# A change to a kernel

A Trainium2 kernel in raw Bass for eight cores. Each change is traced through the code before it is run; then its result is given, and at the end why.

## The inputs

From the reference program:

~~~python
kernel_name = 'mk_seq_postln_d1_jaxref_2048_ff2b0a'
def setup_inputs(seed: int = 0):
    np.random.seed(seed)
    _w = jnp.asarray
    def _L0_attn_setup():
        import jax, jax.numpy as jnp
        import numpy as np
        H = 16
        KVH = 4
        D = 128
        HID = 2048
        EPS = 1e-06
        GROUPS = H // KVH
        def elu_plus_one(x):
            return jax.nn.elu(x) + 1.0
        def _repeat_kv(x, b, s):
            x = x.reshape(b, s, KVH, 1, D)
            x = jnp.broadcast_to(x, (b, s, KVH, GROUPS, D))
            return x.reshape(b, s, H * D)
        def _split_heads(x, b, s, nh):
            return x.reshape(b, s, nh, D).transpose(0, 2, 1, 3)
        key = jax.random.key(seed)
        ks = jax.random.split(key, 8)
        s = 0.02
        return {'hidden_states': jax.random.normal(ks[0], (2, 4096, HID), jnp.float32), 'Wq': jax.random.normal(ks[1], (H * D, HID), jnp.float32) * s, 'bq': jnp.zeros((H * D,), jnp.float32), 'Wk': jax.random.normal(ks[2], (KVH * D, HID), jnp.float32) * s, 'bk': jnp.zeros((KVH * D,), jnp.float32), 'Wv': jax.random.normal(ks[3], (KVH * D, HID), jnp.float32) * s, 'bv': jnp.zeros((KVH * D,), jnp.float32), 'Wo': jax.random.normal(ks[4], (HID, H * D), jnp.float32) * s}
    _L0_attn_in = _L0_attn_setup()
    def _L0_ffn_setup():
        import jax, jax.numpy as jnp
        import numpy as np
        D_MODEL = 2048
        D_FF = 8192
        def absmean_quant(w):
            scale = jnp.mean(jnp.abs(w))
            mask = (jnp.abs(w) >= scale * 0.7).astype(w.dtype)
            return jnp.sign(w) * mask
        key = jax.random.key(seed)
        k_x, k_w1, k_w2 = jax.random.split(key, 3)
        x = jax.random.normal(k_x, (4, 4096, D_MODEL), dtype=jnp.float32)
        w1 = jax.random.normal(k_w1, (D_FF, D_MODEL), dtype=jnp.float32)
        b1 = jnp.zeros((D_FF,), dtype=jnp.float32)
        w2 = jax.random.normal(k_w2, (D_MODEL, D_FF), dtype=jnp.float32)
        b2 = jnp.zeros((D_MODEL,), dtype=jnp.float32)
        return {'x': x, 'w1': w1, 'b1': b1, 'w2': w2, 'b2': b2}
    _L0_ffn_in = _L0_ffn_setup()
    _d = {
        "L0_attn_hidden_states": _L0_attn_in["hidden_states"],
        "L0_attn_Wq": _L0_attn_in["Wq"],
        "L0_attn_bq": _L0_attn_in["bq"],
        "L0_attn_Wk": _L0_attn_in["Wk"],
        "L0_attn_bk": _L0_attn_in["bk"],
        "L0_attn_Wv": _L0_attn_in["Wv"],
        "L0_attn_bv": _L0_attn_in["bv"],
        "L0_attn_Wo": _L0_attn_in["Wo"],
        "L0_ffn_w1": _L0_ffn_in["w1"],
        "L0_ffn_b1": _L0_ffn_in["b1"],
        "L0_ffn_w2": _L0_ffn_in["w2"],
        "L0_ffn_b2": _L0_ffn_in["b2"],
    }
    _x0 = _d["L0_attn_hidden_states"]
    _d["L0_attn_hidden_states"] = jax.random.normal(jax.random.fold_in(jax.random.key(seed), 1), (4, 4096, 2048), dtype=_x0.dtype)
    del _x0
    return _d
~~~

## The kernel

This version passes the check below. Parts that the changes do not touch are left out, as marked.

~~~python
import contextlib
import numpy as np
import concourse.bass as bass
import concourse.mybir as mybir
from concourse.bass_utils import run_bass_kernel_spmd
F32 = mybir.dt.float32
BF16 = mybir.dt.bfloat16
FP8 = mybir.dt.float8e4
AF = mybir.ActivationFunctionType
ALU = mybir.AluOpType
EPS_ATTN = 1e-6
EPS_LN = 1e-5
# ... lines 13 to 16 left out
KB = 1024
# ... lines 18 to 29 left out
NU = 64
# ... lines 31 to 53 left out
WO_BANK = [7, 1, 2, 0]
CL_BANK = [[3, 1, 2, 0], [4, 7, 5, 6], [0, 1, 2, 3], [4, 5, 6, 7]]
F2_BANK = [[4, 5, 6, 7], [0, 1, 2, 3]]
THR1_ITEM = 30
# ... lines 58 to 64 stand in the diff
    es = contextlib.ExitStack()
    def din(name, shape):
        return nc.dram_tensor(name, shape, F32, kind="ExternalInput").ap()
    xb = din("xb", [8, 4, 128, 2048])
    xres = din("xres", [16, 128, 2048])
    wkh = din("wkh", [4, 128, 2048])
# ... lines 71 to 75 left out
    bq = din("bq", [128, 16])
    bk = din("bk", [128, 512])
    bv = din("bv", [128, 512])
    b1 = din("b1", [128, 64])
# ... lines 80 to 95 stand in the diff
    mbf, mbb, mb8 = MB.ap(), MB.bitcast(BF16).ap(), MB.bitcast(FP8).ap()
    mcf, mcb, mc8 = MC.ap(), MC.bitcast(BF16).ap(), MC.bitcast(FP8).ap()
    ident = nc.alloc_sbuf_tensor("ident", [128, 128], BF16).ap()
    kvsb = nc.alloc_sbuf_tensor("kvsb", [128, 512], BF16).ap()
    ksrep = nc.alloc_sbuf_tensor("ksrep", [128, 512], BF16).ap()
    bq_sb = nc.alloc_sbuf_tensor("bq_sb", [128, 16], F32).ap()
    bq1_sb = nc.alloc_sbuf_tensor("bq1_sb", [128, 16], F32).ap()
    b1_sb = nc.alloc_sbuf_tensor("b1_sb", [128, 64], F32).ap()
    stats = nc.alloc_sbuf_tensor("stats", [128, 8 * 24], F32).ap()
# ... lines 105 to 110 stand in the diff
    c_eps_ln = nc.alloc_sbuf_tensor("c_eps_ln", [128, 1], F32).ap()
    PBt = [nc.alloc_psum_tensor(f"PB{i}", [128, 512], F32) for i in range(8)]
    PB = [t.ap() for t in PBt]
# ... lines 114 to 118 left out
    def x_quarter(blk, q):
        base = r3 if blk < 4 else r1
        o = (blk % 4) * 8192 + q * 2048
        return base[:, o:o + 2048]
# ... lines 123 to 126 left out
    def stage(j):
        return maf[:, j * 2048:(j + 1) * 2048] if j < 2 else mbf[:, 0:2048]
# ... lines 129 to 131 left out
    bk1bc, bvbc = mbf[:, 2048:2560], mbf[:, 2560:3072]
# ... lines 133 to 170 left out
    def wo_sb(ic, g):
        base, o = (rw, 0) if g < 2 else (r1, 0)
        o += ic * 1024 + (g % 2) * 512
        return base[:, o:o + 512]
    def wo_pair(half, pr):
        base, o = (rw, 0) if half == 0 else (r1, 0)
# ... lines 177 to 184 left out
    def zt(i):
        return mcf[:, 2048 + (i % 2) * 512: 2048 + (i % 2 + 1) * 512]
    def w2q_sb(s, g, q):
        if s == 0 and g == 0 and q < W2_PRE:
# ... lines 189 to 194 stand in the diff
        o = (j % 2) * 5120 + i * 1024
        return rw8[:, o:o + 1024]
# ... lines 197 to 199 left out
    def xsum(P, i):
        o = (P * 3 + i) * 4096
        return r1[:, o:o + 4096]
    def tq(u, i):
# ... lines 204 to 212 stand in the diff
    def hid(fc, half):
        if half == 0:
            o = (24576 + fc * 512) if fc < 12 else (fc - 12) * 512 if fc < 60 else 30720 + (fc - 60) * 512
            return r1[:, o:o + 512]
        if fc < 32:
            return rw[:, fc * 512:(fc + 1) * 512]
        return r3[:, 16384 + (fc - 32) * 512: 16384 + (fc - 31) * 512]
    def hid_rows(a, b, half):
# ... lines 221 to 229 stand in the diff
        return stats[:, (c % 8) * 24:(c % 8 + 1) * 24]
    def sem(name):
# ... lines 232 to 240 stand in the diff
    d_wq = sems("d_wq", 3)
    d_wo = sems("d_wo", 2)
    d_yi, d_y, d_x1 = sems("d_yi", 3), sems("d_y", 3), sems("d_x1_", 3)
    d_w2s = sems("d_w2s", 2)
# ... lines 245 to 253 stand in the diff
    (v_init, v_kb, v_sk, v_sv, v_kvev, v_m, v_sq, v_at, v_y, v_bn, v_ag, v_x1, v_xb, v_thr,
     v_b, v_w1, v_w2, v_z, v_bz, v_ln, v_lt, v_bs, v_q, v_wk) = [
        sem(n) for n in ("v_init", "v_kb", "v_sk", "v_sv", "v_kvev", "v_m", "v_sq", "v_at", "v_y",
                         "v_bn", "v_ag", "v_x1", "v_xb", "v_thr", "v_b", "v_w1", "v_w2", "v_z",
                         "v_bz", "v_ln", "v_lt", "v_bs", "v_q", "v_wk")]
    a_e, a_abs, a_eq, a_l, a_r, a_x1T, a_ls, a_rs, a_h, a_c, a_ls2, a_rs2 = [
        sem(n) for n in ("a_e", "a_abs", "a_eq", "a_l", "a_r", "a_x1T", "a_ls", "a_rs", "a_h",
                         "a_c", "a_ls2", "a_rs2")]
    p_id, p_b2, p_bs, p_q = [sem(n) for n in ("p_id", "p_b2", "p_bs", "p_q")]
    M1, M4, M5, M6, M7, M2, M3 = range(1, 8)
    def n_m(u, i):
        return 7 * (u - NU_CL) + i
    C1, C4, C5 = 1, 2, 3
    def n_c(u, i):
        return 3 * (u - NU_CL) + i
    VF1, VF2, VH1, VF, VC21, VH2, VC12, VC22 = range(1, 9)
    def n_q(u, i):
        return 8 * (u - NU_CL) + i
# ... lines 272 to 274 left out
    def n_hs(j):
        return 16 * (j + 1)
    Q5, Q1, Q6, Q7, Q2 = range(1, 6)
    def n_qs(j, i):
        return 5 * (j - NU_CL // 2) + i
# ... lines 280 to 299 left out
    def w2_signal(r):
        return d_s7 if r < W2_PRE else (d_st[0], d_st[1], d_mc)[(r - W2_PRE) % 3]
    def w2_load_no(r):
        if r < W2_PRE:
# ... lines 304 to 323 stand in the diff
            e.dma_start(out=stage(w_slot(i)), in_=w_tile(i)).then_inc(d_st[w_slot(i)], 16)
        for i in range(NW_ATT):
            load_w(i)
# ... lines 327 to 365 left out
        for u in range(NU):
# ... lines 367 to 369 left out
            if u + 2 in PRE2_QUAD:
                load_w2(PRE2_QUAD.index(u + 2))
            if 5 + u < NFC and u >= 1:
                load_w1(4 + u)
        load_w1(NFC - 1)
# ... lines 375 to 431 stand in the diff
        e.memset(ident, 1.0).then_inc(p_id)
        e.wait_ge(p_id, 1)
        e.affine_select(ident, ident, pattern=[[-1, 128]], compare_op=ALU.is_equal, fill=0.0,
                        base=0, channel_multiplier=1).then_inc(p_id)
        for blk in range(1, 8):
            for q in range(4):
                e.dma_start(out=x_quarter(blk, q), in_=xb[blk, q]).then_inc(
# ... lines 439 to 470 left out
        def sum_block(j, i):
            a11, a12 = w_half_block(2 * j, 0), w_half_block(2 * j, 1)
            a21, a22 = w_half_block(2 * j + 1, 0), w_half_block(2 * j + 1, 1)
# ... lines 474 to 478 left out
            else:
# ... lines 480 to 483 left out
                e.tensor_tensor(w_sum(j, k), x, y, op, saturate=False).then_inc(p_q)
        for i in (Q5, Q1, Q6, Q7, Q2):
            sum_block(2, i)
        for u in range(NU_CL, NU):
            j, P = u // 2, u % 2
# ... lines 489 to 543 stand in the diff
            e.wait_ge(v_sv, sc + 1)
            for h in range(4):
                ins = e.matmul(PB[4 + h][:, 0:129], sk_sb(sc)[:, h * 128:(h + 1) * 128],
                               sv_sb(sc)[:, h * 129:(h + 1) * 129],
                               start=(sc == 0), stop=(sc == NSC - 1))
            ins.then_inc(t_kv)
        def quarter(blk, q, w, done):
            for c in range(4):
                if q == 0 and w is wv_sb:
                    e.wait_ge(v_kb, 4 * blk + c + 1)
                elif q == 0 and blk == 1:
                    e.wait_ge(v_sv, c + 1)
                for dc in range(4 * q, 4 * q + 4):
                    ins = e.matmul(PB[c], x_oth(blk, dc)[:, c * 128:(c + 1) * 128], w(dc),
# ... lines 558 to 571 stand in the diff
            quarter(0, q, wv_sb, t_v)
        for q in range(4):
            e.wait_ge(d_xq[q], 16)
# ... lines 575 to 578 left out
        for sc in range(8, NSC):
            blk, cc = sc // 4, sc % 4
# ... lines 581 to 689 left out
        for u in range(NU_CL, NU):
# ... lines 691 to 727 left out
            else:
                e.wait_ge(v_q, n_q(u - 1, VH1))
            product(u, M7, w_sum(j, 3), xsum(P, 2))
            if P == 0:
                e.wait_ge(p_q, n_qs(j, Q2))
            if not first:
                e.wait_ge(v_q, n_q(u - 1, VF))
            product(u, M2, w_sum(j, 4), xblk(P, 0, 0))
# ... lines 736 to 787 stand in the diff
        e.memset(c_eps_at, EPS_ATTN).then_inc(v_init)
        e.memset(c_eps_ln, EPS_LN).then_inc(v_init)
# ... lines 790 to 801 stand in the diff
            if 4 <= sc < 8:
                e.wait_ge(v_sk, sc - 3)
            elif sc >= 10:
                e.wait_ge(v_sk, sc - 1)
            e.tensor_tensor(kb1(sc), PB[bank], bk1bc, ALU.add).then_inc(v_kb)
# ... lines 807 to 966 left out
        for P in range(2):
# ... lines 968 to 1004 left out
        def evict_z(s, g, c):
            i = s * 32 + g * 8 + c
            e.wait_ge(t_z, i + 1)
            e.wait_ge(d_zt[i % 2], 16 * (i // 2 + 1))
            e.tensor_tensor(zt(i), PB[F2_BANK[c // 4][c % 4]], zt(i), ALU.add).then_inc(v_z)
            e.wait_ge(v_z, i + 1)
            e.bn_stats(st(c, g), zt(i)).then_inc(v_bz)
        def aggregate(s):
            e.wait_ge(v_bz, 32 * (s + 1))
            e.wait_ge(a_rs, NCH)
            for c in range(8):
                e.bn_aggr(mv[:, 2 * c:2 * c + 2], st_all(c)).then_inc(v_lt)
        for q in range(W2_PRE, 16):
# ... lines 1018 to 1027 stand in the diff
                for q in range(12, 16):
                    tern_w2(g + 1, q)
                for c in range(4):
# ... lines 1031 to 1065 stand in the diff
            e.wait_ge(d_st[j], N_W[i])
            e.activation(stage(j), stage(j), AF.Abs, accum_out=wsum[:, i:i + 1]).then_inc(a_abs)
# ... lines 1068 to 1072 left out
        for sc in range(NSC):
# ... lines 1074 to 1076 left out
            e.activation(ek(sc), kb1(sc), AF.Exp, bias=c_none).then_inc(a_e)
            for i in w_behind_kv(sc):
                abs_tile(i)
        def inverse(m):
# ... lines 1081 to 1083 left out
            else:
                e.wait_ge(v_sk, NSC)
# ... lines 1086 to 1092 stand in the diff
            if n >= 2:
                e.wait_ge(v_sq, n - 1)
            e.activation(eq(n), PB[n % 3], AF.Exp, bias=bq_sb[:, ic:ic + 1]).then_inc(a_eq)
# ... lines 1096 to 1127 left out
        def rstd_all():
            e.wait_ge(v_lt, 8)
            e.wait_ge(v_x1, NCH)
            e.activation(lnv, mv.rearrange("p (c two) -> p c two", two=2)[:, :, 1], AF.Ln,
                         bias=c_eps_ln).then_inc(a_ls2)
            e.wait_ge(a_ls2, 1)
            e.activation(rstd, lnv, AF.Exp, scale=-0.5).then_inc(a_rs2)
        def load_x1r(s, g, c):
            i = s * 32 + g * 8 + c
            if i == 0:
                for j in range(3):
                    e.wait_ge(d_x1[j], 16 * (6 if j == 0 else 5))
                e.wait_ge(v_thr, N_THR[2])
            if i >= 2:
                e.wait_ge(d_zs[i % 2], n_zst(i - 2))
                e.wait_ge(v_bz, i - 1)
            e.dma_start(out=zt(i), in_=x1s[s * 8 + c, :, g * 512:(g + 1) * 512]).then_inc(d_zt[i % 2], 16)
# ... lines 1145 to 1161 stand in the diff
                gelu(u, th, par, PB[CL_BANK[u][o]])
                if o % 2 == 1:
# ... lines 1164 to 1173 left out
        for u in range(NU_CL, NU):
# ... lines 1175 to 1192 left out
            e.wait_ge(v_q, n_q(u, VF))
            gelu(u, 0, 0, tq(u, 3))
            e.wait_ge(v_q, n_q(u, VC21))
            gelu(u, 0, 1, tq(u, 1))
        store_hid(NU - 1, 0)
        e.wait_ge(v_q, n_q(NU - 1, VC12))
        gelu(NU - 1, 1, 0, tq(NU - 1, 2))
# ... lines 1200 to 1236 stand in the diff
        block.vector(vector_program)
        block.scalar(scalar_program)
# ... lines 1239 to 1265 left out
        b, half = c // 2, c % 2
# ... lines 1267 to 1280 left out
        b, half = c // 2, c % 2
        outp[b, half * 2048:(half + 1) * 2048, :] = res.results[c]["out"]
    return outp
~~~

## The check

Each version is built for the chip and then run in the instruction-level simulator with its race detector on. The run must end, and the outputs must be finite and agree with the reference within bounds. A version can fail by a data race, a semaphore race, a deadlock, NaN or inf, wrong values, a read of memory that it has not written, or a refusal by the build. The simulator fills memory that was never written with NaN and refuses most reads of bytes that still belong to an earlier tile.

## Change 1, to the kernel above

~~~diff
--- before.py
+++ after.py
@@ -58,7 +58,9 @@
 W1_PRE = 4
 PRE_ITEM = [48, 52, 56, 60]
 PRE2_QUAD = [40, 43, 46, 49, 52, 55, 58]
-LN_FIRST = 4
+NV = 8
+NSUM = 16
+SUM_MC = 20
 W2_PRE = 7
 def build_nc():
     nc = bass.Bass("TRN2", target_bir_lowering=False)
@@ -80,16 +82,18 @@
     b2 = din("b2", [128, 2048])
     out = nc.dram_tensor("out", [2048, 2048], F32, kind="ExternalOutput").ap()
     x1s = nc.dram_tensor("x1s", [16, 128, 2048], F32, kind="Internal").ap()
-    hd = nc.dram_tensor("hd", [2, 2, 128, 64 * 512], BF16, kind="Internal").ap()
+    hd = nc.dram_tensor("hd", [2, 128, 64 * 512], BF16, kind="Internal").ap()
+    hdc = nc.dram_tensor("hdc", [2, 4, 128, 64 * 128], BF16, kind="Internal").ap()
+    w2s = nc.dram_tensor("w2s", [2, 5, 128, 32 * 512], FP8, kind="Internal").ap()
     zs = nc.dram_tensor("zs", [16, 128, 2048], F32, kind="Internal").ap()
-    w2qd = nc.dram_tensor("w2qd", [4, 128, 64 * 512], FP8, kind="Internal").ap()
+    w2qd = nc.dram_tensor("w2qd", [4, 128, 64 * 256], BF16, kind="Internal").ap()
     R1 = nc.alloc_sbuf_tensor("R1", [128, 32768], BF16)
     R3 = nc.alloc_sbuf_tensor("R3", [128, 32768], BF16)
     RW = nc.alloc_sbuf_tensor("RW", [128, 16384], BF16)
     MA = nc.alloc_sbuf_tensor("MA", [128, 4096], F32)
     MB = nc.alloc_sbuf_tensor("MB", [128, 4096], F32)
     MC = nc.alloc_sbuf_tensor("MC", [128, 3072], F32)
-    r1, r1f = R1.ap(), R1.bitcast(F32).ap()
+    r1, r1f, r18 = R1.ap(), R1.bitcast(F32).ap(), R1.bitcast(FP8).ap()
     r3, r3f, r38 = R3.ap(), R3.bitcast(F32).ap(), R3.bitcast(FP8).ap()
     rw, rwf, rw8 = RW.ap(), RW.bitcast(F32).ap(), RW.bitcast(FP8).ap()
     maf, mab = MA.ap(), MA.bitcast(BF16).ap()
@@ -105,6 +109,9 @@
     mv = nc.alloc_sbuf_tensor("mv", [128, 16], F32).ap()
     lnv = nc.alloc_sbuf_tensor("lnv", [128, 8], F32).ap()
     rstd = nc.alloc_sbuf_tensor("rstd", [128, 8], F32).ap()
+    mv2 = nc.alloc_sbuf_tensor("mv2", [128, 16], F32).ap()
+    lnv2 = nc.alloc_sbuf_tensor("lnv2", [128, 8], F32).ap()
+    rstd2 = nc.alloc_sbuf_tensor("rstd2", [128, 8], F32).ap()
     thr = nc.alloc_sbuf_tensor("thr", [128, 8], F32).ap()
     c_none = nc.alloc_sbuf_tensor("c_none", [128, 1], F32).ap()
     c_eps_at = nc.alloc_sbuf_tensor("c_eps_at", [128, 1], F32).ap()
@@ -189,6 +196,11 @@
             o = 2 * q * KB if q < 4 else (2 + 2 * q) * KB
             return mb8[:, o:o + 2 * KB]
         return r38[:, q * 2048:(q + 1) * 2048]
+    def w2q_pairs(g, q):
+        if g == 0 and q < W2_PRE:
+            o = q * KB if q < 4 else (1 + q) * KB
+            return mbb[:, o:o + KB]
+        return r3[:, q * 1024:(q + 1) * 1024]
     def w_half_block(fc, hf):
         return w1q_sb(fc)[:, hf * 1024:(hf + 1) * 1024]
     def w_sum(j, i):
@@ -204,9 +216,11 @@
         o = 2560 + ((u % 2) * 4 + i) * 512
         return rwf[:, o:o + 512]
     def hb(P, half, par):
-        base, o = (rw, 13312) if P == 0 else (r1, 30720)
-        o += half * 1024 + par * 512
-        return base[:, o:o + 512]
+        if P == 1:
+            v = hb_half(1, half).rearrange("p (c two s) -> p c two s", c=4, two=2)
+            return v[:, :, par, :]
+        o = 13312 + half * 1024 + par * 512
+        return rw[:, o:o + 512]
     def hb_half(P, half):
         base, o = (rw, 13312) if P == 0 else (r1, 30720)
         return base[:, o + half * 1024: o + (half + 1) * 1024]
@@ -221,9 +235,36 @@
         base, o = (r1, (24576 + a * 512) if a < 12 else (a - 12) * 512 if a < 60 else 30720) if half == 0 else (
             (rw, a * 512) if a < 32 else (r3, 16384 + (a - 32) * 512))
         return base[:, o:o + (b - a) * 512]
-    def zre(c):
-        return stage(c % 3)
-    zbuf = stage
+    zre = mbf[:, 0:2048]
+    def w_blk(i):
+        if i == 1:
+            return r18[:, 0:16 * KB]
+        base, o = {2: (rw8, 0), 3: (r38, 0), 4: (rw8, 16), 5: (r38, 32), 6: (r38, 16), 7: (r38, 48)}[i]
+        return base[:, o * KB:(o + 16) * KB]
+    def h_slot(k):
+        if k < 6:
+            return r1[:, 8192 + k * 4096: 8192 + (k + 1) * 4096]
+        return mbb[:, 4096:8192] if k == 6 else mcb[:, 0:4096]
+    H_SLOT = [(2, 5, 6, 3, 0, 1, 4, 7)]
+    for v in range(1, NV):
+        p = H_SLOT[-1]
+        H_SLOT.append((p[1], p[4], p[5], p[2], p[7], p[0], p[3], p[6]))
+    def h_op(v, i):
+        return h_slot(H_SLOT[v][i - 1])
+    def z_sum(v, half, j):
+        o = half * 2048 + (v % 2 if v < 4 else 1) * 1024 + j * 512
+        return maf[:, o:o + 512]
+    def z_pair(v, half):
+        o = half * 2048 + (v % 2 if v < 4 else 1) * 1024
+        return maf[:, o:o + 1024]
+    def z_row(half):
+        return maf[:, half * 2048:(half + 1) * 2048]
+    def sum_in(n, l, k):
+        o = (n % 2) * 4 * KB + (2 * l + k) * KB
+        return mb8[:, o:o + KB]
+    def sum_out(n, k):
+        o = ((5 * n + k) % 4) * KB
+        return mb8[:, 10 * KB + o: 11 * KB + o] if n < SUM_MC else mc8[:, 8 * KB + o: 9 * KB + o]
     def st(c, g):
         return stats[:, (c % 8) * 24 + g * 6:(c % 8) * 24 + (g + 1) * 6]
     def st_all(c):
@@ -232,9 +273,9 @@
         return es.enter_context(nc.semaphore(name))
     def sems(name, n):
         return [sem(f"{name}{i}") for i in range(n)]
-    d_bq, d_b1, d_bk, d_bv, d_b2 = [sem(n) for n in ("d_bq", "d_b1", "d_bk", "d_bv", "d_b2")]
-    d_wk, d_wv, d_x0, d_xq = sems("d_wk", 4), sems("d_wv", 4), sems("d_x0_", 4), sems("d_xq", 4)
-    d_x = sems("d_x", 8)
+    d_con, d_b2 = sem("d_con"), sem("d_b2")
+    d_wk0, d_kx, d_wv, d_xq = sem("d_wk0"), sems("d_kx", 4), sems("d_wv", 4), sems("d_xq", 4)
+    d_x = {blk: sem(f"d_x{blk}") for blk in range(2, 8)}
     d_st = sems("d_st", 3)
     d_h = sems("d_h", 3)
     d_s7, d_mc = sem("d_s7"), sem("d_mc")
@@ -245,9 +286,10 @@
     d_hs = sems("d_hs", 4)
     d_ha, d_hb = sems("d_ha", 4), sems("d_hb", 4)
     d_zt, d_zs = sems("d_zt", 2), sems("d_zs", 2)
-    d_zl, d_o1, d_zb, d_o2 = sems("d_zl", 3), sems("d_o1_", 3), sems("d_zb", 3), sems("d_o2_", 3)
-    d_w2l = sems("d_w2l", 4)
-    d_o3 = sem("d_o3")
+    d_zl, d_o1, d_o2 = sem("d_zl"), sem("d_o1"), sems("d_o2_", 2)
+    d_sr, d_sw = sems("d_sr", 2), sems("d_sw", 4)
+    d_wl, d_xr, d_zo = sems("d_wl", 7), sems("d_xr", 4), sems("d_zo", 2)
+    v_ln2 = sem("v_ln2")
     t_k, t_v, t_kv, t_q, t_n, t_qk, t_wo, t_tr, t_thr, t_cl, t_m, t_w2, t_z = [
         sem(n) for n in ("t_k", "t_v", "t_kv", "t_q", "t_n", "t_qk", "t_wo", "t_tr", "t_thr",
                          "t_cl", "t_m", "t_w2", "t_z")]
@@ -304,20 +346,34 @@
             return 16 * (r + 1)
         j = (r - W2_PRE) % 3
         return 16 * ((N_ST[j] + 32 if j < 2 else 0) + (r - W2_PRE) // 3 + 1)
+    G5, G2, G1, G4, G3, G7, G6 = range(1, 8)
+    A11, A12, A22, A21 = range(4)
+    F_LAST = {G5: 2, G2: 4, G1: 6, G4: 8, G3: 10, G7: 11, G6: 12}
+    def n_f(v, i):
+        return n_m(NU - 1, M3) + 7 * v + i
+    def n_v(v, k):
+        return n_q(NU - 1, VC22) + 12 * v + k
+    S5, D12, S2, S1, D21 = range(1, 6)
+    def n_s(v, k):
+        return 8 + 5 * v + k
+    def n_sw(n, r):
+        return 16 * len(range(r, 5 * n, 4))
+    def f_bank(v, i):
+        return (7 * v + i + 3) % 8
     def n_zst(i):
         return 16 * (i // 2 + 1)
     def sync_program(e):
-        e.dma_start(out=stage(0), in_=wkh[0]).then_inc(d_wk[0], 16)
-        e.dma_start(out=bk1bc, in_=bk).then_inc(d_bk, 16)
-        e.dma_start(out=bvbc, in_=bv).then_inc(d_bv, 16)
-        e.dma_start(out=bq_sb, in_=bq).then_inc(d_bq, 16)
-        e.dma_start(out=b1_sb, in_=b1).then_inc(d_b1, 16)
+        e.dma_start(out=stage(0), in_=wkh[0]).then_inc(d_wk0, 16)
+        e.dma_start(out=bk1bc, in_=bk).then_inc(d_con, 16)
+        e.dma_start(out=bvbc, in_=bv).then_inc(d_con, 16)
+        e.dma_start(out=bq_sb, in_=bq).then_inc(d_con, 16)
+        e.dma_start(out=b1_sb, in_=b1).then_inc(d_con, 16)
         e.wait_ge(v_sk, 8)
         e.wait_ge(t_kv, 8)
-        def load_hid(P, half, a, b, signal):
-            e.wait_ge(d_hs[2 * P + half], n_hs((b - 1) // 2))
+        def load_hid(half, a, b, signal):
+            e.wait_ge(d_hs[half], n_hs((b - 1) // 2))
             e.dma_start(out=hid_rows(a, b, half),
-                        in_=hd[P, half, :, a * 512:b * 512]).then_inc(signal, 16)
+                        in_=hd[half, :, a * 512:b * 512]).then_inc(signal, 16)
         def load_w(i):
             if W_PREV[i] >= 0:
                 e.wait_ge(a_abs, W_PREV[i] + 1)
@@ -375,57 +431,95 @@
         load_w2(W2_PRE)
         load_w2(W2_PRE + 1)
         e.wait_ge(v_w2, W2_PRE)
-        load_hid(0, 0, 0, 12, d_ha[0])
+        load_hid(0, 0, 12, d_ha[0])
         e.wait_ge(t_m, n_m(62, M3))
-        load_hid(0, 0, 12, 36, d_ha[1])
+        load_hid(0, 12, 36, d_ha[1])
         e.wait_ge(t_m, n_m(63, M3))
         for r in range(W2_PRE + 2, W2_PRE + 5):
             load_w2(r)
-        load_hid(0, 0, 36, 60, d_ha[2])
+        load_hid(0, 36, 60, d_ha[2])
         for r in range(W2_PRE + 5, 15):
             load_w2(r)
         e.wait_ge(d_hs[2], n_hs(31))
         e.wait_ge(d_hs[3], n_hs(31))
-        load_hid(0, 0, 60, 64, d_ha[3])
+        load_hid(0, 60, 64, d_ha[3])
         e.wait_ge(v_q, n_q(63, VC22))
         e.wait_ge(a_h, n_h(63, H22))
         e.wait_ge(d_hs[1], n_hs(31))
-        load_hid(0, 1, 0, 16, d_hb[0])
+        load_hid(1, 0, 16, d_hb[0])
         load_w2(15)
         for i in range(1, 4):
             load_w2(15 + i)
-            load_hid(0, 1, 16 * i, 16 * i + 16, d_hb[i])
+            load_hid(1, 16 * i, 16 * i + 16, d_hb[i])
         for r in range(19, 64):
             load_w2(r)
+        def load_h(v, k):
+            half, kk = (0, 0, 1, 1)[k], (0, 1, 1, 0)[k]
+            dst = h_op(v, {A11: G3, A12: G7, A22: G4, A21: G6}[k])
+            e.dma_start(out=dst, in_=hdc[half, v % 4, :, kk * 4096:(kk + 1) * 4096]).then_inc(d_ha[k], 16)
+        def load_w(gp, i):
+            if i == G5:
+                src = w2qd[2 * gp + 1, :, 8192:16384]
+            elif i == G2:
+                src = w2qd[2 * gp, :, 0:8192]
+            else:
+                src = w2s[gp, {G1: 0, G4: 1, G3: 2, G6: 3, G7: 4}[i]]
+            dst = {G5: r1, G2: rw}[i][:, 0:8192] if i in (G5, G2) else w_blk(i)
+            e.dma_start(out=dst, in_=src).then_inc(d_wl[i - 1], 16)
         e.wait_ge(t_z, 28)
-        load_hid(1, 0, 0, 12, d_ha[0])
-        load_hid(1, 0, 12, 36, d_ha[1])
-        load_hid(1, 0, 36, 60, d_ha[2])
-        load_hid(1, 0, 60, 64, d_ha[3])
-        def reload_w2(g, qt):
-            if qt < 3:
-                e.wait_ge(t_w2, 15 * (3 + g) + 4 * (qt + 1))
-            else:
-                e.wait_ge(t_z, 8 * (4 + g))
-            e.dma_start(out=r38[:, qt * 8192:(qt + 1) * 8192],
-                        in_=w2qd[g, :, qt * 8192:(qt + 1) * 8192]).then_inc(d_w2l[qt], 16)
+        for k in (A11, A12, A22, A21):
+            load_h(0, k)
         e.wait_ge(d_w2s[0], 16 * 32)
         e.wait_ge(d_w2s[1], 16 * 32)
-        for qt in range(4):
-            reload_w2(0, qt)
-        for i in range(4):
-            load_hid(1, 1, 16 * i, 16 * i + 16, d_hb[i])
-        for g in range(1, 4):
-            for qt in range(4):
-                reload_w2(g, qt)
-        for j in range(3):
-            e.wait_ge(d_o2[j], 16 * (3 if j < 2 else 2))
-        e.wait_ge(d_o3, 16)
+        load_w(0, G5)
+        e.wait_ge(t_w2, 45 + 4)
+        load_w(0, G2)
+        for r in range(4):
+            e.wait_ge(d_sw[r], n_sw(NSUM, r))
+        e.wait_ge(t_w2, 45 + 8)
+        load_w(0, G1)
+        load_w(0, G4)
+        e.wait_ge(t_w2, 45 + 12)
+        load_w(0, G3)
+        e.wait_ge(t_z, 32)
+        load_w(0, G7)
+        load_w(0, G6)
+        for v in range(1, NV):
+            if v == 1:
+                e.wait_ge(v_w2, 64)
+            else:
+                e.wait_ge(t_m, n_f(v - 2, G6))
+            e.wait_ge(v_bs, n_s(v - 1, S5))
+            load_h(v, A11)
+            e.wait_ge(t_m, n_f(v - 1, G5))
+            load_h(v, A12)
+            if v == 4:
+                load_w(1, G5)
+                e.wait_ge(t_m, n_f(3, G2))
+                load_w(1, G2)
+            e.wait_ge(t_m, n_f(v - 1, G1))
+            load_h(v, A22)
+            e.wait_ge(t_m, n_f(v - 1, G4))
+            e.wait_ge(v_bs, n_s(v - 1, D21))
+            load_h(v, A21)
+            if v == 4:
+                for r in range(4):
+                    e.wait_ge(d_sw[r], n_sw(2 * NSUM, r))
+                load_w(1, G1)
+                load_w(1, G4)
+                for i in (G3, G7, G6):
+                    e.wait_ge(t_m, n_f(3, i))
+                    load_w(1, i)
+        e.wait_ge(v_ln2, 9)
+        e.dma_start(out=out[1920:2048, 1024:2048], in_=z_row(1)[:, 1024:2048]).then_inc(d_o2[1], 16)
+        e.wait_ge(d_o2[0], 16 * 4)
+        e.wait_ge(d_o2[1], 16 * 5)
+        e.wait_ge(d_o1, 16 * 8)
     def gpsimd_program(e):
         for q in range(4):
             if q >= 1:
-                e.dma_start(out=rw[:, q * 2048:(q + 1) * 2048], in_=wkh[q]).then_inc(d_wk[q], 16)
-            e.dma_start(out=x_quarter(0, q), in_=xb[0, q]).then_inc(d_x0[q], 16)
+                e.dma_start(out=rw[:, q * 2048:(q + 1) * 2048], in_=wkh[q]).then_inc(d_kx[q], 16)
+            e.dma_start(out=x_quarter(0, q), in_=xb[0, q]).then_inc(d_kx[q], 16)
         for q in range(4):
             e.dma_start(out=rw[:, 8192 + q * 2048: 8192 + (q + 1) * 2048],
                         in_=wvh[q]).then_inc(d_wv[q], 16)
@@ -489,55 +583,47 @@
             if j + 1 < 32:
                 for i in (Q5,) if P == 0 else (Q1, Q6, Q7, Q2):
                     sum_block(j + 1, i)
-        def store_w2(g, q):
-            e.wait_ge(v_w2, g * 16 + q + 1)
-            e.dma_start(out=w2qd[g, :, q * 2048:(q + 1) * 2048],
-                        in_=w2q_sb(0, g, q)).then_inc(d_w2s[g % 2], 16)
-        def store_z(s, g, c):
-            i = s * 32 + g * 8 + c
-            e.wait_ge(v_z, i + 1)
-            e.dma_start(out=zs[s * 8 + c, :, g * 512:(g + 1) * 512], in_=zt(i)).then_inc(d_zs[i % 2], 16)
-        for q in range(16):
-            store_w2(0, q)
-        for c in range(4):
-            store_z(0, 0, c)
-        for g in range(4):
-            if g < 3:
-                for q in range(12):
-                    store_w2(g + 1, q)
-            for c in range(4, 8):
-                store_z(0, g, c)
-            if g < 3:
-                for q in range(12, 16):
-                    store_w2(g + 1, q)
-                for c in range(4):
-                    store_z(0, g + 1, c)
-        e.wait_ge(d_zs[0], 16 * 16)
-        e.wait_ge(d_zs[1], 16 * 16)
-        e.wait_ge(d_w2s[0], 16 * 32)
-        e.wait_ge(d_w2s[1], 16 * 32)
-        e.wait_ge(t_z, 32)
-        for c in range(3):
-            e.dma_start(out=zre(c), in_=zs[c]).then_inc(d_zl[c], 16)
+        def load_piece(n):
+            gp, p = n // NSUM, n % NSUM
+            if p == 0:
+                for r in range(2):
+                    e.wait_ge(d_w2s[r], 256 * (gp + 1))
+            for l in range(2):
+                src = w2qd[2 * gp + l].rearrange("p (k c) -> p k c", k=2)[:, :, p * 512:(p + 1) * 512]
+                o = (n % 2) * 2 * KB + l * KB
+                e.dma_start(out=mbb[:, o:o + KB].rearrange("p (k c) -> p k c", k=2),
+                            in_=src).then_inc(d_sr[n % 2], 16)
+        e.wait_ge(t_z, 8)
+        load_piece(0)
+        load_piece(1)
+        for n in range(2 * NSUM):
+            gp, p = n // NSUM, n % NSUM
+            b11, b12, b21, b22 = sum_in(n, 0, 0), sum_in(n, 1, 0), sum_in(n, 0, 1), sum_in(n, 1, 1)
+            e.wait_ge(d_sr[n % 2], 32 * (n // 2 + 1))
+            if n == SUM_MC:
+                e.wait_ge(d_zs[0], 16 * 16)
+                e.wait_ge(d_zs[1], 16 * 16)
+            for k, (x, y, op) in enumerate(((b11, b22, ALU.add), (b21, b11, ALU.subtract),
+                                            (b12, b22, ALU.subtract), (b11, b12, ALU.add),
+                                            (b21, b22, ALU.add))):
+                m = 5 * n + k
+                if m >= 4:
+                    e.wait_ge(d_sw[m % 4], 16 * (m // 4))
+                e.tensor_tensor(sum_out(n, k), x, y, op, saturate=False).then_inc(p_q)
+                e.wait_ge(p_q, n_qs(31, Q2) + m + 1)
+                e.dma_start(out=w2s[gp, k, :, p * 1024:(p + 1) * 1024],
+                            in_=sum_out(n, k)).then_inc(d_sw[m % 4], 16)
+            if n + 2 < 2 * NSUM:
+                load_piece(n + 2)
         for c in range(8):
+            if c >= 1:
+                e.wait_ge(d_o1, 16 * c)
+            else:
+                for r in range(2):
+                    e.wait_ge(d_zs[r], 16 * 16)
+            e.dma_start(out=zre, in_=zs[c]).then_inc(d_zl, 16)
             e.wait_ge(v_ln, c + 1)
-            e.dma_start(out=out[c * 128:(c + 1) * 128, :], in_=zre(c)).then_inc(d_o1[c % 3], 16)
-            if c + 3 < 8:
-                e.wait_ge(d_o1[c % 3], 16 * (c // 3 + 1))
-                e.dma_start(out=zre(c + 3), in_=zs[c + 3]).then_inc(d_zl[c % 3], 16)
-            if c == LN_FIRST - 1:
-                for k in range(4):
-                    store_z(1, 0, k)
-        for k in range(4, 8):
-            store_z(1, 0, k)
-        for g in range(1, 3):
-            for c in range(8):
-                store_z(1, g, c)
-        for c in range(8):
-            e.wait_ge(v_ln, 8 + c + 1)
-            n = 2048 if c < 7 else 1024
-            e.dma_start(out=out[1024 + c * 128: 1024 + (c + 1) * 128, 0:n],
-                        in_=zbuf(c % 3)[:, 0:n]).then_inc(d_o2[c % 3], 16)
+            e.dma_start(out=out[c * 128:(c + 1) * 128, :], in_=zre).then_inc(d_o1, 16)
     def tensor_program(e):
         def kv_products(sc):
             e.wait_ge(v_sk, sc + 1)
@@ -558,14 +644,11 @@
                                    start=(dc == 0), stop=(dc == 15))
                 if q == 3:
                     ins.then_inc(done)
-        e.wait_ge(d_wk[1], 16)
-        e.wait_ge(d_x0[1], 16)
+        e.wait_ge(d_kx[1], 32)
         for q in range(4):
             if q == 0:
                 e.wait_ge(v_wk, 1)
-            else:
-                e.wait_ge(d_wk[q], 16)
-            e.wait_ge(d_x0[q], 16)
+            e.wait_ge(d_kx[q], 32 if q else 16)
             quarter(0, q, wk_sb, t_k)
         for q in range(4):
             e.wait_ge(d_wv[q], 16)
@@ -736,52 +819,51 @@
             if not first:
                 e.wait_ge(v_q, n_q(u - 1, VH2))
             product(u, M3, w_half_block(2 * j, 0), xblk(P, 0, 1))
-        for s in range(2):
-            for g in range(4 if s == 0 else 3):
-                for P in range(2):
-                    p = s * 8 + 2 * g + P
-                    for q in range(16):
-                        if P == 0:
-                            if s == 0:
-                                e.wait_ge(v_w2, g * 16 + q + 1)
-                            elif q % 4 == 0:
-                                e.wait_ge(d_w2l[q // 4], 16 * (g + 1))
-                        if g == 0 and P == 0 and q in (0, 3, 9, 15):
-                            e.wait_ge(d_ha[(0, 3, 9, 15).index(q)], 16 * (s + 1))
-                        if g == 0 and P == 1 and q % 4 == 0:
-                            e.wait_ge(d_hb[q // 4], 16 * (s + 1))
-                        for j in range(4):
-                            fc = 4 * q + j
-                            for cc in range(4):
-                                if fc == 0:
-                                    if p >= 2:
-                                        e.wait_ge(v_z, 4 * (p - 2) + cc + 1)
-                                    elif p == 0:
-                                        e.wait_ge(a_c, n_c(63, C5))
-                                        e.wait_ge(v_q, n_q(63, VF2) if cc else n_q(62, VC22))
-                                    elif cc == 0:
-                                        e.wait_ge(v_q, n_q(63, VC22))
-                                ins = e.matmul(PB[F2_BANK[P][cc]], hid(fc, P)[:, cc * 128:(cc + 1) * 128],
-                                               w2q_sb(s, g, q)[:, j * 512:(j + 1) * 512],
-                                               start=(fc == 0), stop=(fc == 63))
-                                if fc == 63:
-                                    ins.then_inc(t_z)
-                        if P == 1 and q < 15:
-                            ins.then_inc(t_w2)
-        for c in range(8):
-            e.wait_ge(v_z, 48 + c + 1)
-            for q in range(16):
-                if c == 0 and q % 4 == 0:
-                    e.wait_ge(d_w2l[q // 4], 16 * 4)
-                for j in range(4):
-                    fc = 4 * q + j
-                    ins = e.matmul(PB[F2_BANK[c // 4][c % 4]],
-                                   hid(fc, c // 4)[:, (c % 4) * 128:(c % 4 + 1) * 128],
-                                   w2q_sb(1, 3, q)[:, j * 512:(j + 1) * 512],
-                                   start=(fc == 0), stop=(fc == 63))
-            ins.then_inc(t_z)
+        for g in range(4):
+            for P in range(2):
+                p = 2 * g + P
+                for q in range(16):
+                    if P == 0:
+                        e.wait_ge(v_w2, g * 16 + q + 1)
+                    if g == 0 and P == 0 and q in (0, 3, 9, 15):
+                        e.wait_ge(d_ha[(0, 3, 9, 15).index(q)], 16)
+                    if g == 0 and P == 1 and q % 4 == 0:
+                        e.wait_ge(d_hb[q // 4], 16)
+                    for j in range(4):
+                        fc = 4 * q + j
+                        for cc in range(4):
+                            if fc == 0:
+                                if p >= 2:
+                                    e.wait_ge(v_z, 4 * (p - 2) + cc + 1)
+                                elif p == 0:
+                                    e.wait_ge(a_c, n_c(63, C5))
+                                    e.wait_ge(v_q, n_q(63, VF2) if cc else n_q(62, VC22))
+                                elif cc == 0:
+                                    e.wait_ge(v_q, n_q(63, VC22))
+                            ins = e.matmul(PB[F2_BANK[P][cc]], hid(fc, P)[:, cc * 128:(cc + 1) * 128],
+                                           w2q_sb(0, g, q)[:, j * 512:(j + 1) * 512],
+                                           start=(fc == 0), stop=(fc == 63))
+                            if fc == 63:
+                                ins.then_inc(t_z)
+                    if P == 1 and q < 15:
+                        ins.then_inc(t_w2)
+        for v in range(NV):
+            for i in range(1, 8):
+                m = 7 * v + i - 1
+                if m < 8:
+                    e.wait_ge(v_z, 25 + m)
+                else:
+                    e.wait_ge(v_q, n_v((m - 8) // 7, F_LAST[(m - 8) % 7 + 1]))
+                if v % 4 == 0:
+                    e.wait_ge(d_wl[i - 1], 16 * (v // 4 + 1))
+                if i not in (G4, G3):
+                    e.wait_ge(v_bs, n_s(v, {G5: S5, G2: S2, G1: S1, G7: D12, G6: D21}[i]))
+                for f in range(32):
+                    ins = e.matmul(PB[f_bank(v, i)], h_op(v, i)[:, f * 128:(f + 1) * 128],
+                                   w_blk(i)[:, f * 512:(f + 1) * 512], start=(f == 0), stop=(f == 31))
+                ins.then_inc(t_m)
     def vector_program(e):
-        e.wait_ge(d_wk[0], 16)
+        e.wait_ge(d_wk0, 16)
         e.tensor_copy(rw[:, 0:2048], stage(0)).then_inc(v_wk)
         e.wait_ge(v_wk, 1)
         e.memset(c_none, -1.0).then_inc(v_init)
@@ -790,12 +872,12 @@
         e.memset(ones, 1.0).then_inc(v_init)
         for sc in (0, 1, 2, 3, 8, 9):
             e.memset(sv_sb(sc), 1.0).then_inc(v_init)
-        e.wait_ge(d_bk, 16)
+        e.wait_ge(d_con, 64)
         e.tensor_scalar(bk1bc, bk1bc, 1.0, None, ALU.add).then_inc(v_init)
-        e.wait_ge(d_bq, 16)
+        e.wait_ge(d_con, 64)
         e.tensor_scalar(bq1_sb, bq_sb, 1.0, None, ALU.add).then_inc(v_init)
         e.wait_ge(v_init, 12)
-        e.wait_ge(d_bv, 16)
+        e.wait_ge(d_con, 64)
         bv3 = bvbc.rearrange("p (h e) -> p h e", h=4)
         def add_bk(sc, bank):
             e.wait_ge(t_k, sc + 1)
@@ -1018,10 +1100,39 @@
             tern_w2(0, q)
         for c in range(4):
             evict_z(0, 0, c)
+        def h_sums(v, which):
+            a11, a12, a22, a21 = [h_op(v, i) for i in (G3, G7, G4, G6)]
+            for k in which:
+                e.wait_ge(v_bs, n_s(v, k) - 1)
+                if k == S5:
+                    e.wait_ge(d_ha[A11], 16 * (v + 2))
+                    e.wait_ge(d_ha[A12], 16 * (v + 2))
+                    if v >= 1:
+                        e.wait_ge(t_m, n_f(v - 1, G2))
+                    e.tensor_tensor(h_op(v, G5), a11, a12, ALU.add).then_inc(v_bs)
+                elif k == D12:
+                    e.wait_ge(d_ha[A22], 16 * (v + 2))
+                    e.tensor_tensor(a12, a12, a22, ALU.subtract).then_inc(v_bs)
+                elif k == S2:
+                    e.wait_ge(d_ha[A21], 16 * (v + 2))
+                    if v >= 1:
+                        e.wait_ge(t_m, n_f(v - 1, G3))
+                    e.tensor_tensor(h_op(v, G2), a21, a22, ALU.add).then_inc(v_bs)
+                elif k == S1:
+                    if v >= 1:
+                        e.wait_ge(t_m, n_f(v - 1, G7))
+                    else:
+                        for r in range(4):
+                            e.wait_ge(d_sw[r], n_sw(SUM_MC, r))
+                    e.tensor_tensor(h_op(v, G1), a11, a22, ALU.add).then_inc(v_bs)
+                else:
+                    e.tensor_tensor(a21, a21, a11, ALU.subtract).then_inc(v_bs)
         for g in range(4):
             if g < 3:
                 for q in range(12):
                     tern_w2(g + 1, q)
+            else:
+                h_sums(0, (S5, D12, S2, S1, D21))
             for c in range(4, 8):
                 evict_z(0, g, c)
             if g < 3:
@@ -1031,35 +1142,79 @@
                     evict_z(0, g + 1, c)
         aggregate(0)
         e.wait_ge(v_lt, 8)
-        e.wait_ge(a_rs2, 1)
-        for c in range(8):
-            e.wait_ge(d_zl[c % 3], 16 * (c // 3 + 1))
-            e.tensor_scalar(zre(c), zre(c), mv[:, 2 * c:2 * c + 1], rstd[:, c:c + 1],
+        def add(v, k, half, j, i, before, op=ALU.add):
+            z = z_sum(v, half, j)
+            if before:
+                e.wait_ge(v_q, n_v(v, before))
+            if op == ALU.add:
+                e.tensor_tensor(z, PB[f_bank(v, i)], z, op).then_inc(v_q)
+            else:
+                e.tensor_tensor(z, z, PB[f_bank(v, i)], op).then_inc(v_q)
+        def stats_of(v, k, half, j):
+            e.wait_ge(v_q, n_v(v, k))
+            e.bn_stats(st(half * 4 + v % 4, 2 * (v // 4) + j), z_sum(v, half, j)).then_inc(v_bz)
+        def wait_z(v, half):
+            if v < 4:
+                e.wait_ge(d_xr[2 * half + v % 2], 16 * (v // 2 + 1))
+            else:
+                e.wait_ge(d_xr[2 * half], 32 * (v - 2))
+        def finish(v, half):
+            c, n = half * 4 + v % 4, 2 * (v - 4) + half
+            e.wait_ge(v_bz, 32 + 4 * v + 3 + half)
+            e.bn_aggr(mv2[:, 2 * c:2 * c + 2], st_all(c)).then_inc(v_lt)
+            e.wait_ge(v_lt, 8 + n + 1)
+            e.wait_ge(a_rs2, 2 + n)
+            for o, w in ((0, 2048),) if n < 7 else ((0, 1024), (1024, 1024)):
+                zh = z_row(half)[:, o:o + w]
+                e.tensor_scalar(zh, zh, mv2[:, 2 * c:2 * c + 1], rstd2[:, c:c + 1],
+                                ALU.subtract, ALU.mult).then_inc(v_ln2)
+        def first_ln(c):
+            if c == 0:
+                e.wait_ge(a_rs2, 1)
+            e.wait_ge(d_zl, 16 * (c + 1))
+            e.tensor_scalar(zre, zre, mv[:, 2 * c:2 * c + 1], rstd[:, c:c + 1],
                             ALU.subtract, ALU.mult).then_inc(v_ln)
-            if c == LN_FIRST - 1:
-                for k in range(4):
-                    evict_z(1, 0, k)
-        for k in range(4, 8):
-            evict_z(1, 0, k)
-        for g in range(1, 3):
-            for c in range(8):
-                evict_z(1, g, c)
-        for c in range(8):
-            i = 56 + c
-            e.wait_ge(t_z, i + 1)
-            e.wait_ge(d_zb[c % 3], 32 * (c // 3 + 1))
-            zg = zbuf(c % 3)[:, 1536:2048]
-            e.tensor_tensor(zg, PB[F2_BANK[c // 4][c % 4]], zg, ALU.add).then_inc(v_z)
-            e.wait_ge(v_z, i + 1)
-            e.bn_stats(st(c, 3), zg).then_inc(v_bz)
-            e.wait_ge(v_bz, i + 1)
-            e.bn_aggr(mv[:, 2 * c:2 * c + 2], st_all(c)).then_inc(v_lt)
-            e.wait_ge(v_lt, 8 + c + 1)
-            e.wait_ge(a_rs2, 2 + c)
-            for o, n in ((0, 2048),) if c < 7 else ((0, 1024), (1024, 1024)):
-                zh = zbuf(c % 3)[:, o:o + n]
-                e.tensor_scalar(zh, zh, mv[:, 2 * c:2 * c + 1], rstd[:, c:c + 1],
-                                ALU.subtract, ALU.mult).then_inc(v_ln)
+        for v in range(NV):
+            nxt = v + 1 < NV
+            for half in range(2):
+                wait_z(v, half)
+            e.wait_ge(t_m, n_f(v, G5))
+            add(v, 1, 0, 0, G5, 0, ALU.subtract)
+            add(v, 2, 0, 1, G5, 0)
+            e.wait_ge(t_m, n_f(v, G2))
+            add(v, 3, 1, 0, G2, 0)
+            add(v, 4, 1, 1, G2, 0, ALU.subtract)
+            if nxt:
+                h_sums(v + 1, (S5, D12))
+            if v >= 4:
+                first_ln(2 * (v - 4))
+            e.wait_ge(t_m, n_f(v, G1))
+            add(v, 5, 0, 0, G1, 1)
+            add(v, 6, 1, 1, G1, 4)
+            e.wait_ge(t_m, n_f(v, G4))
+            add(v, 7, 0, 0, G4, 5)
+            add(v, 8, 1, 0, G4, 3)
+            stats_of(v, 8, 1, 0)
+            e.wait_ge(t_m, n_f(v, G3))
+            add(v, 9, 0, 1, G3, 2)
+            add(v, 10, 1, 1, G3, 6)
+            stats_of(v, 9, 0, 1)
+            if v >= 4:
+                first_ln(2 * (v - 4) + 1)
+            if nxt:
+                h_sums(v + 1, (S2,))
+            e.wait_ge(t_m, n_f(v, G7))
+            add(v, 11, 0, 0, G7, 7)
+            stats_of(v, 11, 0, 0)
+            if v >= 4:
+                finish(v, 0)
+            if nxt:
+                h_sums(v + 1, (S1, D21))
+            e.wait_ge(t_m, n_f(v, G6))
+            add(v, 12, 1, 1, G6, 10)
+            stats_of(v, 12, 1, 1)
+            if v >= 4:
+                finish(v, 1)
     def scalar_program(e):
         def abs_tile(i):
             j = w_slot(i)
@@ -1086,7 +1241,7 @@
             e.activation(rn(m), PB[5 + m % 2], AF.Ln, bias=c_eps_at).then_inc(a_l)
             e.wait_ge(a_l, m + 1)
             e.activation(rn(m), rn(m), AF.Exp, scale=-1.0).then_inc(a_r)
-        e.wait_ge(d_bq, 16)
+        e.wait_ge(d_con, 64)
         e.wait_ge(v_sk, NSC)
         for n, (ic, t) in enumerate(QORD):
             e.wait_ge(t_q, n + 1)
@@ -1145,17 +1300,23 @@
         def store_hid(u, half):
             j, P = u // 2, u % 2
             e.wait_ge(a_h, n_h(u, H21 if half == 0 else H22))
-            e.dma_start(out=hd[P, half, :, 2 * j * 512:(2 * j + 2) * 512],
-                        in_=hb_half(P, half)).then_inc(d_hs[2 * P + half], 16)
+            if P == 0:
+                e.dma_start(out=hd[half, :, 2 * j * 512:(2 * j + 2) * 512],
+                            in_=hb_half(P, half)).then_inc(d_hs[half], 16)
+            else:
+                e.dma_start(out=hdc[half, :, :, 2 * j * 128:(2 * j + 2) * 128].rearrange("c p f -> p c f"),
+                            in_=hb_half(P, half).rearrange("p (c f) -> p c f", c=4)).then_inc(d_hs[2 + half], 16)
         def gelu(u, half, par, src):
             j, P = u // 2, u % 2
             if j == 0 and P == 1:
                 e.wait_ge(p_b2, NCH)
             if j >= 1 and par == 0:
                 e.wait_ge(d_hs[2 * P + half], n_hs(j - 1))
+            if P == 1:
+                src = src.rearrange("p (c s) -> p c s", c=4)
             e.activation(hb(P, half, par), src, AF.Gelu,
                          bias=b1_sb[:, 2 * j + par:2 * j + par + 1]).then_inc(a_h)
-        e.wait_ge(d_b1, 16)
+        e.wait_ge(d_con, 64)
         for u in range(NU_CL):
             for o, (th, par) in enumerate(((0, 0), (0, 1), (1, 0), (1, 1))):
                 e.wait_ge(t_cl, 4 * u + o + 1)
@@ -1200,37 +1361,79 @@
         e.wait_ge(v_q, n_q(NU - 1, VC22))
         gelu(NU - 1, 1, 1, tq(NU - 1, 0))
         store_hid(NU - 1, 1)
+        def store_w2(g, q):
+            e.wait_ge(v_w2, g * 16 + q + 1)
+            e.dma_start(out=w2qd[g, :, q * 1024:(q + 1) * 1024],
+                        in_=w2q_pairs(g, q)).then_inc(d_w2s[g % 2], 16)
+        def store_z(g, c):
+            i = g * 8 + c
+            e.wait_ge(v_z, i + 1)
+            e.dma_start(out=zs[c, :, g * 512:(g + 1) * 512], in_=zt(i)).then_inc(d_zs[i % 2], 16)
+        def turn_z(g, a):
+            for c in range(a, a + 4, 2):
+                store_z(g, c)
+                store_z(g, c + 1)
+                for i in range(g * 8 + c + 2, g * 8 + c + 4):
+                    if i < 32:
+                        load_x1r(0, i // 8, i % 8)
+        def load_xr(v, half):
+            if v < 2:
+                e.wait_ge(v_w2, 64)
+            else:
+                e.wait_ge(d_zo[half], 16 * (v - 1))
+                e.wait_ge(v_bz, 32 + 4 * (v - 2) + 3 + half)
+            e.dma_start(out=z_pair(v, half),
+                        in_=x1s[8 + half * 4 + v, :, 0:1024]).then_inc(d_xr[2 * half + v % 2], 16)
+        def load_xg(v, half):
+            c = 8 + half * 4 + v % 4
+            if v == 4:
+                e.wait_ge(d_zo[half], 16 * 4)
+                e.wait_ge(v_bz, 32 + 4 * 3 + 3 + half)
+            else:
+                e.wait_ge(d_o2[half], 16 * (v - 4))
+            e.dma_start(out=z_row(half)[:, 0:1024], in_=zs[c, :, 0:1024]).then_inc(d_xr[2 * half], 16)
+            e.dma_start(out=z_row(half)[:, 1024:2048], in_=x1s[c, :, 1024:2048]).then_inc(d_xr[2 * half], 16)
+        load_x1r(0, 0, 0)
+        load_x1r(0, 0, 1)
+        for q in range(16):
+            store_w2(0, q)
+        turn_z(0, 0)
         for g in range(4):
-            for c in range(8):
-                load_x1r(0, g, c)
+            if g < 3:
+                for q in range(12):
+                    store_w2(g + 1, q)
+            else:
+                for v in range(2):
+                    for half in range(2):
+                        load_xr(v, half)
+            turn_z(g, 4)
+            if g < 3:
+                for q in range(12, 16):
+                    store_w2(g + 1, q)
+                turn_z(g + 1, 0)
         rstd_all()
-        for g in range(3):
-            for c in range(8):
-                load_x1r(1, g, c)
-        for c in range(8):
-            if c == 0:
-                e.wait_ge(d_zs[0], 16 * 28)
-                e.wait_ge(d_zs[1], 16 * 28)
-                for j in range(3):
-                    e.wait_ge(d_o1[j], 16 * (3 if j < 2 else 2))
-            if c < 3:
-                e.dma_start(out=zbuf(c % 3)[:, 0:1536], in_=zs[8 + c, :, 0:1536]).then_inc(d_zb[c % 3], 16)
-                e.dma_start(out=zbuf(c % 3)[:, 1536:2048],
-                            in_=x1s[8 + c, :, 1536:2048]).then_inc(d_zb[c % 3], 16)
-        for c in range(8):
-            e.wait_ge(v_lt, 8 + c + 1)
-            e.wait_ge(v_ln, 8)
-            e.activation(lnv[:, c:c + 1], mv[:, 2 * c + 1:2 * c + 2], AF.Ln, bias=c_eps_ln).then_inc(a_ls2)
-            e.wait_ge(a_ls2, 2 + c)
-            e.activation(rstd[:, c:c + 1], lnv[:, c:c + 1], AF.Exp, scale=-0.5).then_inc(a_rs2)
-            if c + 3 < 8:
-                n = c + 3
-                e.wait_ge(d_o2[c % 3], 16 * (c // 3 + 1))
-                e.dma_start(out=zbuf(n % 3)[:, 0:1536], in_=zs[8 + n, :, 0:1536]).then_inc(d_zb[n % 3], 16)
-                e.dma_start(out=zbuf(n % 3)[:, 1536:2048],
-                            in_=x1s[8 + n, :, 1536:2048]).then_inc(d_zb[n % 3], 16)
-        e.wait_ge(v_ln, 17)
-        e.dma_start(out=out[1920:2048, 1024:2048], in_=zbuf(1)[:, 1024:2048]).then_inc(d_o3, 16)
+        for v in range(4):
+            for half in range(2):
+                e.wait_ge(v_q, n_v(v, 11 + half))
+                e.dma_start(out=zs[8 + half * 4 + v, :, 0:1024],
+                            in_=z_pair(v, half)).then_inc(d_zo[half], 16)
+                if v < 2:
+                    load_xr(v + 2, half)
+                elif v == 3:
+                    load_xg(4, half)
+        for v in range(4, NV):
+            for half in range(2):
+                c, n = half * 4 + v % 4, 2 * (v - 4) + half
+                e.wait_ge(v_lt, 8 + n + 1)
+                e.activation(lnv2[:, c:c + 1], mv2[:, 2 * c + 1:2 * c + 2], AF.Ln, bias=c_eps_ln).then_inc(a_ls2)
+                e.wait_ge(a_ls2, 2 + n)
+                e.activation(rstd2[:, c:c + 1], lnv2[:, c:c + 1], AF.Exp, scale=-0.5).then_inc(a_rs2)
+                e.wait_ge(v_ln2, n + 1)
+                w = 2048 if n < 7 else 1024
+                e.dma_start(out=out[1024 + c * 128: 1024 + (c + 1) * 128, 0:w],
+                            in_=z_row(half)[:, 0:w]).then_inc(d_o2[half], 16)
+                if v + 1 < NV:
+                    load_xg(v + 1, half)
     with nc.Block() as block:
         block.sync(sync_program)
         block.gpsimd(gpsimd_program)
~~~

### Trace

1. The diff, in order.
- Constants: `NV`, `NSUM`, `SUM_MC` replace `LN_FIRST`.
- DRAM: `hd` keeps P=0; `hdc`, `w2s` are new; `w2qd` is typed as BF16 pairs.
- SBUF: `r18`, `mv2`, `lnv2`, `rstd2`.
- Views: `w2q_pairs`, interleaved `hb` for P=1, `w_blk`, `h_slot`, `H_SLOT`, `z_sum`, `sum_in`, `sum_out`.
- Semaphores: `d_con`, `d_kx`, `d_sr`, `d_sw`, `d_wl`, `d_xr`, `d_zo`, `v_ln2`.
- Sync loads h and weight blocks; gpsimd forms weight sums and carries the first output half; tensor runs seven products for each of eight v; vector adds `h_sums`, `add`, `stats_of`, `finish`; scalar stores w2 and z and computes the tail's rstd.

2. Space. The big regions are 65536+65536+32768+16384+16384+12288 = 208896 bytes. The printed small ones are ident 256, kvsb and ksrep 2048, bq pair 128, b1 256, stats 768, mv/lnv/rstd 128, the new three 128, thr 32, and three 4-byte constants: 212652 in all. With the constants padded to 32 bytes it is 212736. The Trainium skill (SBUF page) gives about 208 KiB usable, 212992. It fits. Semaphores: four constants become one (-3), eight become five (-3), `d_x` -2, the tail 17 become 24 (+7); net -1.

3. Merged starts. Can `d_con` or `d_kx` be met early? Four DMAs reach 64 and every printed wait asks for 64. `d_kx[0]` receives only x, 16, and tensor asks 16; Wk 0 is covered by `v_wk`. The others get 32 and are asked for 32. Full totals close this.

4. Is the algebra right? With G5..G6 = 1..7, the weight sums are b11+b22, b21-b11, b12-b22, b11+b12, b21+b22, loaded as G1, G4, G3, G6, G7. G5 takes B22 (`2 * gp + 1`, second half), G2 takes B11. The h operands are A11 for G3, A22 for G4, A11+A12, A12-A22, A21+A22, A11+A22, A21-A11. Outputs: C11 = -G5+G1+G4+G7, C12 = G5+G3, C21 = G2+G4, C22 = -G2+G1+G3+G6. These are Strassen's identities with matching signs.

5. Layouts. A piece is 512 BF16 pairs, 1024 FP8 bytes, from each 8192-pair half; `sum_in` offsets (2l+k) KB match. `w2s` takes p*1024, 16 pieces = 16384 = 32*512. `hb` for P=1 holds c, par, s; the store takes 256 per c to `2 * j * 128`; a load of kk*4096 gives 32 blocks of 128. FP8 sums lie within ±2.

6. Slots of h. v=0: G5→2, G2→5, G1→6, G4→3, G3→0, G7→1, G6→4, spare 7. v=1 becomes G5→5, G2→0, G1→1, G4→6, G3→7, G7→2, G6→3, spare 4. Each new writer needs the old reader done: S5 waits `n_f(v - 1, G2)`, S2 waits G3, S1 waits G7, A12 waits G5, A22 waits G1, A21 waits G4 and D21, A11 waits G6 of v-2 (slot 4 at v=2). Every edge is present, and the recurrence repeats it for v=7.

7. In-place D12 and D21: does any later sum need the old value? S5 reads a12 before D12, S2 reads a21 before D21, and each op waits `n_s(v, k) - 1`. G4 and G3 have no direct wait, but PE has already waited S1 for G1, and vector reached S1 after `d_ha` for A11 and A22. That rests on `v_bs` standing at 8 first; its earlier increments are left out.

8. First loads over old data. `t_z` 28 means g=3, P=0 is finished, so r1 is free while P=1 reads rw and r3. G2 into rw 0..16 KB waits `t_w2` 49, fc 0..15 consumed. G1 (r3 0..16 KB, w2 q 0..7) and G4 (rw 16..32 KB, fc 16..31) wait 53. G3 (r3 32..48 KB, fc 32..47) waits 57. G7 and G6 wait `t_z` 32. The w2 stores reading r3 are complete by `d_w2s` 512.

9. MB and MC. Pieces use MB 0..8 KB, outputs 10..14 KB; both follow `t_z` 8 and `d_w2s` 256, so g=0 weights are read and stored. Slot 6 is MB 8..16 KB; S1 at v=0 waits `n_sw(SUM_MC, r)`, 25 stores each, m=0..99. From n=20 outputs lie in MC 8..12 KB, the zt area, after both `d_zs` reach 256. Slot 7 is MC 0..8 KB after `v_w2` 64. `zre` follows the last sum.

10. Can this deadlock? Vector stops in `h_sums(0, ...)` before evicting z 28..31. S1 needs only n<20; gpsimd blocks on `d_zs` at n=20, later. Pieces 16..19 need `d_w2s` 512, hence the stores of g=3, which scalar issues before `turn_z(3, 4)`, with terns already done. P=1 of g=3 needs `v_z` up to 24, also done. D12 of v+1 needs A22, so G1 of v, whose bank was G2 of v-1, already drained. At v=4, sync loads A12, G5, G2 and A22 and A21 without waiting on a v=4 product. No cycle is found.

11. PSUM. `f_bank` equals (m+4)%8. m=0 takes bank 4 after `v_z` 25; m=4 takes bank 0 after 29; m=8 takes bank 4 after `n_v(0, 2)`; m=55 waits on m=47, v=6 G6's predecessor by index, i=6, `F_LAST` 11. The counts 2, 4, 6, 8, 10, 11, 12 match the adds. Vector takes one PSUM input each time.

12. z buffers. `load_xr(2, half)` waits `d_zo` 16 and `v_bz` 35+half; stats order is (1,0), (0,1), (0,0), (1,1), so 3 and 4 are right. `d_xr[2 * half]` is 32 before v=4, then 64, 96; `wait_z` asks 32*(v-2). `load_xg(5)` waits `d_o2` 16. `zs` rows were complete at `d_zo` 64. `stats` reuse follows `v_lt` 8.

13. Tail. n=0..7 gives `v_lt` 9..16, `a_ls2` and `a_rs2` 2..9. n=7 splits: scalar stores at `v_ln2` 8, sync at 9. `d_o2` ends at 64 and 80, `d_o1` at 128. All are awaited.

14. Could a g=2 store satisfy the `d_w2s[0]` 256 wait of piece 0 while a g=0 store is in flight? The guard would be in `tern_w2`, which is left out; the printed lines do not show a failure.

15. Forecast: no fault follows from the printed lines. The riskiest new access is S1's write over the MB sum outputs, closed by `n_sw(SUM_MC, r)`. The remaining risk sits in the unseen `v_bs` and `tern_w2` counts.

Verdict before the run: it passes the check (chance of passing: 77 in 100).

### Result

The version failed with a data race.

~~~text
RaceCondition: Single-core race (core 0)
WRITE(MC) without proper synchronization with prior op READ(MC) which is DVE instruction #1309, but this WRITE is only synchronized with DVE instructions through #1308.
Prior Instruction I-5347 : DVE BNStats out=[dt.float32@stats_set+186:[[192, 128], [1, 6]]] in=[dt.float32@MC_set+2560:[[3072, 128], [1, 512]]]  update:S[v_bz]++1
Current Instruction I-1719 :  PL TensorTensor out=[dt.float8e4@MC_set+10240:[[12288, 128], [1, 1024]]] in=[dt.float8e4@MB_set+2048:[[16384, 128], [1, 1024]], dt.float8e4@MB_set+3072:[[16384, 128], [1, 1024]]] op=AluOpType.subtract  update:S[p_q]++1
~~~

## Trying a fix

The Pool write is `b12 - b22` at n=20, k=2: its inputs are MB 2048 and 3072, and m=102 puts the output at byte 8192 + 2048 = 10240 of MC. That byte is float 2560, the start of `zt(31)`, which `e.bn_stats(st(c, g), zt(i))` reads as DVE #1309. Under `if n == SUM_MC:` the change waits only for both `d_zs` at 256. Those stores start at `v_z` 32, signalled by the last eviction's add, DVE #1308. The store and `bn_stats` then read `zt(31)` independently, so a finished store does not finish `bn_stats`. The repair must order Pool's first MC output after that read, and `v_bz` 32 is its completion. The wait belongs beside the `d_zs` waits. `load_x1r`, `load_xr` and `load_xg(4, half)` already wait for `v_bz`; later `load_xg` calls follow a finished normalisation.

~~~diff
--- before.py
+++ after.py
@@ -602,4 +602,5 @@
             e.wait_ge(d_sr[n % 2], 32 * (n // 2 + 1))
             if n == SUM_MC:
+                e.wait_ge(v_bz, 32)
                 e.wait_ge(d_zs[0], 16 * 16)
                 e.wait_ge(d_zs[1], 16 * 16)
~~~

Exactly 32 `evict_z` calls precede `stats_of`, so `v_bz` 32 covers `zt(30)` and `zt(31)`, and every later MC output follows in Pool's order. Later increments come after `aggregate(0)` has waited for 32. No cycle appears: before those evictions `h_sums(0, ...)` needs only the stores of n below 20. The remaining risk is a second fault in the long tail that this race hid, since its counts rest partly on left-out lines. Chance of passing: 84 in 100.

The patched version passed the check.

The run confirms that waiting for `v_bz` 32 closes the reported race and that no later fault shows in the simulator; the patched version was not run on a chip. The wait cures the fault. The forecast says that `h_sums(0, ...)` "needs only the stores of n below 20"; it also waits for loads, as in `e.wait_ge(d_ha[A11], 16 * (v + 2))`. The text before the patch says that `load_xr` already waits for `v_bz`; it does so only from `v` = 2 on, and its first loads into MA wait for `v_w2` 64 instead. That text also has the stores start at `v_z` 32; each waits for its own `v_z` count, and only the last one, of `zt(31)`, waits for 32.

## Why change 1 failed

The deciding rule is that a reader's end is shown only by its own completion count or by something ordered after it. The Trainium skill's overview gives the ground: engines run independently, and unsynced access to the same memory is a real hazard.

Whether a chip would be harmed is unclear (not run). The order is absent, but the store's roughly 2 µs completion, by the DMA page, probably hides it.

The trace in hindsight. Step 9 visited the place and closed it too soon: outputs from n=20 lie in "the zt area, after both `d_zs` reach 256". It took the store for the last reader of `zt`, although the printed `evict_z` has another.

The older reuse of this buffer, `load_x1r`, shows both guards from its third load on: `e.wait_ge(d_zs[i % 2], n_zst(i - 2))` and `e.wait_ge(v_bz, i - 1)`. Step 12 itself checked `v_bz` for the z pairs, yet step 9 did not ask the same of `zt`.

Step 15 then named S1's write over MB as the riskiest access, and the unguarded one was in MC. Its forecast that no fault follows from the printed lines was false: `evict_z`, `store_z` and the waits at `SUM_MC` are all printed. It placed the remaining risk in unseen counts, and the patched version passed with those untouched.

Step 2 is also weaker than it reads. `ones` and `wsum` are used in printed code but their definitions are left out of the print, so 212736 bytes is not shown there to be the full total. The counts recomputed in steps 6, 11 and 12 hold.

To carry over. When a change gives a staging buffer a new writer on another engine, list every reader of the old bytes and require a wait that covers each one's own completion; a store's semaphore covers only the store's own read and what was ordered before the store, not a statistics read that runs independently of it.
